# A change to a kernel

A Trainium2 kernel in raw Bass. Each change is traced through the code before it is run; then its result is given, and at the end why.

## The inputs

The reference program's inputs, by name, type and shape:

~~~text
L0_attn_a_x: float32 [8, 256, 128]
L0_attn_a_Wq: float32 [128, 1024]
L0_attn_a_Wk: float32 [128, 1024]
L0_attn_a_Wv: float32 [128, 1024]
L0_attn_a_Wo: float32 [1024, 128]
L0_attn_a_bo: float32 [128]
L0_attn_b_W_in: float32 [772, 128]
L0_attn_b_conv_w: float32 [512, 4]
L0_attn_b_conv_b: float32 [512]
L0_attn_b_dt_bias: float32 [4]
L0_attn_b_A_log: float32 [4]
L0_attn_b_D: float32 [4]
L0_attn_b_norm_w: float32 [256]
L0_attn_b_W_out: float32 [128, 256]
L0_ffn_shared_w1: float32 [512, 128]
L0_ffn_shared_w2: float32 [128, 512]
L0_ffn_experts_w1: float32 [8, 512, 128]
L0_ffn_experts_w2: float32 [8, 128, 512]
L0_ffn_gate_w: float32 [8, 128]
~~~

## The kernel

This version passes the check below. Parts that the changes do not touch are left out, as marked.

~~~python
from contextlib import ExitStack
import numpy as np
import concourse.bass as bass
from concourse import mybir
from concourse.alu_op_type import AluOpType as ALU
F32 = mybir.dt.float32
F32R = mybir.dt.float32r
BF16 = mybir.dt.bfloat16
I32 = mybir.dt.int32
U32 = mybir.dt.uint32
ACT = mybir.ActivationFunctionType
AX = mybir.AxisListType
P = 128
# ... lines 14 to 19 stand in the diff
SCALE = DH ** -0.5
LARGE = 3.0e38
def phase_semaphore(nc, sems, name):
    sems.append(nc.alloc_semaphore(name))
    return sems[-1]
def end_phase(nc, sems):
# ... lines 26 to 31 stand in the diff
    return last
def attention_steps(behind, jobs, ahead):
    s = []
    for p in range(PAIRS):
# ... lines 36 to 47 left out
        if jobs:
            s.append(("k", p))
        if p >= 2:
# ... lines 51 to 56 stand in the diff
    s += v[0] + [("turn", 7), ("values", 6)] + v[1] + [("outT", 5), ("values", 7)]
# ... lines 58 to 64 stand in the diff
            return ctx.enter_context(nc.sbuf_tensor(name, shape, dt))
        def sem(name):
            return phase_semaphore(nc, sems, name)
# ... lines 68 to 74 left out
        ident = sb("ident", [P, P])
# ... lines 76 to 78 left out
        bias = sb("bias", [P, H, QW])
        stats = sb("stats", [P, TB, 6])
        mv = sb("mv", [P, TB, 2])
        veps = sb("veps", [P, TB])
# ... lines 83 to 88 stand in the diff
        S = sb("S", [P, 4, QW])
# ... lines 90 to 95 left out
        bank = [ctx.enter_context(nc.psum_tensor(f"bank{i}", [P, 512], F32)) for i in range(8)]
# ... lines 97 to 114 left out
        consts = sem("consts")
        bias_ok = sem("bias_ok")
        xb_ok = sem("xb_ok")
        mean_ok = sem("mean_ok")
        stat_ok = sem("stat_ok")
# ... lines 120 to 125 stand in the diff
        et_ps = sem("et_ps")
# ... lines 127 to 144 left out
        x_ok = sem("x_ok")
        passed = sem("passed")
# ... lines 147 to 149 left out
        def rows(run, eng):
# ... lines 151 to 155 left out
        with nc.Block() as block:
            @block.sync
            def _(sp):
                x_tiles = dram["x"].rearrange("(t p) d -> p t d", p=P)
                sp.dma_start(X[:, 0:2 * TB, :], x_tiles[:, 0:2 * TB, :]).then_inc(x_in, 16)
                for i, name in enumerate(WEIGHTS):
                    if i >= 2:
                        sp.wait_ge(rest_ok, i - 1)
                    sp.dma_start(w_raw[:, i % 2, :], dram[name]).then_inc(w_in[name], 16)
                    if i == 1:
                        sp.dma_start(wo[:, :], dram["wo"]).then_inc(wo_in, 16)
                        sp.dma_start(X[:, 2 * TB:T, :], x_tiles[:, 2 * TB:T, :]).then_inc(x_rest, 16)
                for name in w:
                    sp.dma_start(w[name][:, :], dram[name]).then_inc(later_in, 16)
                sp.wait_ge(clear_ok, 1)
                for c in range(3):
                    sp.wait_ge(clear_ok, c + 1)
                    for layer in range(LAYERS):
                        sp.dma_start(dram[f"slots{layer}"].rearrange("(c t p) d -> c p t d", p=P, c=3)[c],
                                     clear[:, :, :]).then_inc(cleared, 16)
                sp.wait_ge(later_in, 16 * len(w))
                sp.wait_ge(cleared, 16 * 3 * LAYERS)
            @block.gpsimd
            def _(pool):
                pool.dma_start(bo[:, :], dram["bo"].rearrange("(a d) -> a d", a=1).broadcast_to([P, D]))\
                    .then_inc(bo_in, 16)
                pool.memset(ident[:, :], 1.0).then_inc(consts, 1)
                pool.wait_ge(consts, 1)
# ... lines 184 to 189 stand in the diff
                pool.wait_ge(consts, 6)
# ... lines 191 to 199 left out
                def reciprocal_root(b):
                    pool.wait_ge(var_ok, b + 1)
                    pool.tensor_tensor(rstd[:, :], veps[:, :], half[:, :], ALU.pow).then_inc(rstd_ok, 1)
# ... lines 203 to 208 left out
                def add_bo(b):
                    pool.wait_ge(xn_ok, b + 1)
                    Xb = X[:, bass.ds(b * TB, TB), :]
                    pool.tensor_tensor(Xb, Xb, bo[:, :].rearrange("p (a d) -> p a d", a=1).broadcast_to([P, TB, D]),
                                       ALU.add).then_inc(xb_ok, 1)
# ... lines 214 to 222 stand in the diff
                for c in range(3):
# ... lines 224 to 229 stand in the diff
                    for t in range(TB):
                        dve.bn_stats(stats[:, t, :], X[:, bass.ds(b * TB + t, 1), :]).then_inc(mean_ok, 1)
                    dve.wait_ge(mean_ok, b * 4 + 2)
                    dve.sem_inc(passed, 1)
                    for t in range(TB):
                        dve.bn_aggr(mv[:, t, :], stats[:, t, :]).then_inc(mean_ok, 1)
                    dve.wait_ge(mean_ok, b * 4 + 4)
                    dve.tensor_scalar(veps[:, :], mv[:, :, 1], EPS, None, ALU.add).then_inc(var_ok, 1)
                def row_norm(b):
                    dve.wait_ge(rstd_ok, b + 1)
                    if not (isinstance(b, int) and b == 0):
                        dve.wait_ge(xT_ps, b)
                    for t in range(TB):
# ... lines 243 to 248 stand in the diff
                def k_out(b, p, ps):
# ... lines 250 to 256 left out
                def run(b, steps):
                    for step, p in steps:
# ... lines 259 to 299 left out
                        elif step == "project":
# ... lines 301 to 303 left out
                            Xr = X[:, bass.ds(r * TB, TB), :]
                            dve.tensor_tensor(Xr, O_ps[:, 0:TB * D].rearrange("p (t d) -> p t d", t=TB), Xr,
# ... lines 306 to 311 stand in the diff
                                      ALU.subtract).then_inc(rest_ok, 1)
                dve.wait_ge(x_in, 16)
                row_stats(0)
# ... lines 315 to 324 left out
                row_norm(1)
                for i in range(4):
                    v_out(0, i)
# ... lines 328 to 333 stand in the diff
                    act.wait_ge(q_ps, b * PAIRS + p + 1)
                    act.activation(qT[:, p, :], ps[:, 0:N], ACT.Copy).then_inc(q_ok, 1)
# ... lines 336 to 340 left out
                def xT_out(b):
                    act.wait_ge(xT_ps, b + 1)
                    act.activation(xT[:, 0, :], side[:, 0:N], ACT.Copy).then_inc(xT_ok, 1)
                def weights_lead(i, name):
                    act.wait_ge(w_in[name], 16)
                    act.activation(WEIGHTS[name][:, 0, :], w_raw[:, i % 2, :], ACT.Copy).then_inc(lead_ok, 1)
                def run(b, steps):
                    for step, p in steps:
                        if step == "exps":
                            for h in (2 * p, 2 * p + 1):
# ... lines 351 to 353 left out
                                for q, (c0, c1) in enumerate(((0, P), (P, QW))):
                                    last = act.activation(E[:, h % 4, c0:c1], S[:, h % 4, c0:c1], ACT.Exp,
                                                          bias=low[:, h % 4, q:q + 1], scale=-1.0)
# ... lines 357 to 386 left out
            def _(pe):
# ... lines 388 to 401 left out
                def run(b, steps):
                    behind = ("project", 0) in steps
# ... lines 404 to 516 left out
E_N = 8
HID = 512
HC = HID // P
NSLOT = 2 * B * N // P + E_N - 1
LAYERS = 2
ROW = D + 2
RESULTS = 2 * T * P
def slot_steps(eng, step, end):
# ... lines 525 to 529 left out
    for j in range(35, end):
# ... lines 531 to 550 stand in the diff
        prior = sb("prior", [P, E_N])
        tile_i = sb("tile_i", [1, NSLOT], I32)
        tile_no = sb("tile_no", [1, NSLOT])
        result_i = sb("result_i", [P, T, 2], I32)
# ... lines 555 to 565 left out
        ratio = sb("ratio", [P, T])
        whole = sb("whole", [P, T])
# ... lines 568 to 570 left out
        tiles = sb("tiles", [P, E_N])
# ... lines 572 to 577 left out
        after = sb("after", [1, NSLOT, E_N])
# ... lines 579 to 587 left out
        gate = sb("gate", [P, 4])
# ... lines 589 to 598 stand in the diff
        logit_ps = sem("logit_ps")
# ... lines 600 to 606 left out
        sent = sem("sent")
# ... lines 608 to 618 left out
        h_ok = sem("h_ok")
# ... lines 620 to 625 stand in the diff
        slots, results = dram[f"slots{layer}"], dram[f"results{layer}"]
        J = NSLOT
        def add_results(eng, g, s, done):
            eng.wait_ge(so_ok, GROUPS)
            eng.wait_ge(back[g], 16)
            for k in range(2):
                eng.tensor_tensor(X[:, s, :], X[:, s, :], Y[:, s, k, :], ALU.add).then_inc(done, 1)
                eng.wait_ge(done, 2 * g + k + 1)
        with nc.Block() as block:
            @block.sync
            def _(sp):
                def load(j, n):
                    sp.dma_start(xg[:, n % 4, :], slots[bass.ds(j * P, P), :]).then_inc(xg_in[n % 4], 16)
                def step(j, n):
                    if n + 4 < J:
                        sp.wait_ge(tag_ok, j + 1)
                        load(j + 4, n)
                sp.wait_ge(sent, 16 * 2 * T)
                for j in range(4):
                    load(j, j)
                slot_steps(sp, step, J)
                for n in range(4):
                    sp.wait_ge(y_out[n], 16 * ((J + 3 - n) // 4))
                for g in range(GROUPS):
# ... lines 650 to 670 stand in the diff
                pool.iota(prior_i[:, :], [[-1, E_N]], base=E_N, channel_multiplier=0).then_inc(consts, 1)
# ... lines 672 to 683 stand in the diff
                for t in range(T):
# ... lines 685 to 691 stand in the diff
                    pool.indirect_dma_start(
                        results, bass.IndirectOffsetOnAxis(ap=to[:, n % 4:n % 4 + 1].bitcast(U32), axis=0),
# ... lines 694 to 700 stand in the diff
                def chain(instruction):
                    nonlocal n
                    n += 1
                    instruction.then_inc(stat, 1)
# ... lines 705 to 728 stand in the diff
                for k, choice in enumerate((first, second)):
                    chain(dve.tensor_reduce(best[:, k, :], L[:, :, :], AX.X, ALU.max))
                    chain(dve.tensor_tensor(eq[:, :, :], L[:, :, :], over_experts(best[:, k, :]), ALU.is_equal))
# ... lines 732 to 734 left out
                    if k == 0:
                        chain(dve.scalar_tensor_tensor(out=L[:, :, :], in0=first[:, :, :], scalar=-LARGE,
                                                       in1=L[:, :, :], op0=ALU.mult, op1=ALU.add))
                dve.tensor_tensor(picked[:, T:2 * T, :], first[:, :, :], second[:, :, :], ALU.add)\
                   .then_inc(picked_ok, 1)
# ... lines 740 to 747 stand in the diff
                chain(dve.tensor_scalar(count_i[:, :], bank[5][:, T * E_N:(T + 1) * E_N], float(P - 1), None,
                                        ALU.add))
                chain(dve.tensor_scalar(tiles_i[:, :], count_i[:, :], 7, None, ALU.logical_shift_right))
# ... lines 751 to 772 left out
                def weights(j, n):
# ... lines 774 to 776 left out
                    dve.tensor_copy(up[:, n % 2, :], w["e1"][:, bass.ds(start, HID)]).then_inc(up_ok, 1)
# ... lines 778 to 791 left out
                weights(0, 0)
# ... lines 793 to 806 stand in the diff
                    for c in range(HC):
                        act.wait_ge(sh_ps, g * HC + c + 1)
                        if g >= 2:
                            act.wait_ge(so_ps, g - 1)
                        act.activation(hT_s[:, g % 2, c, :], bank[c][:, :], ACT.Silu).then_inc(sh_ok, 1)
                def step(j, n):
                    if n < J:
                        act.wait_ge(h_ps, j + 1)
                        if n >= 2:
                            act.wait_ge(y_ps, j - 1)
                        act.activation(hT[:, n % 2, :], bank[2 + n % 2][:, :], ACT.Silu).then_inc(h_ok, 1)
                    if n >= 1:
                        act.wait_ge(tag_ok, j)
                        act.wait_ge(y_ps, j)
# ... lines 821 to 826 stand in the diff
                    pe.wait_ge(xT_ok, g + 1)
                    for t in range(GROUP * g, GROUP * g + GROUP):
# ... lines 829 to 839 left out
                def shared_out(g):
# ... lines 841 to 843 left out
                    for t in range(GROUP):
                        for c in range(HC):
# ... lines 846 to 862 stand in the diff
                pe.matmul(bank[5][:, 0:width], below[:, :], flat[:, T * E_N:T * E_N + width], start=True, stop=False)
# ... lines 864 to 871 left out
                def turn_x(j, n):
# ... lines 873 to 875 left out
                    pe.transpose(bank[n % 2][:, 0:P], xg[:, n % 4, 0:D], ident[:, :]).then_inc(xt_ps, 1)
# ... lines 877 to 901 left out
                pe.wait_ge(sh_ok, GROUPS * HC)
                turn_x(0, 0)
                slot_steps(pe, step, J + 1)
NH = 4
# ... lines 906 to 916 stand in the diff
            return ctx.enter_context(nc.sbuf_tensor(f"m_{name}", shape, dt))
        def sem(name):
            return phase_semaphore(nc, sems, f"m_{name}")
# ... lines 920 to 925 left out
        norm_w = sb("norm_w", [P, 2])
# ... lines 927 to 938 stand in the diff
# ... lines 939 to 966 left out
        msq = sb("msq", [P, GT])
        yr = sb("yr", [P, GT])
        yT = sb("yT", [P, 2, GT * P])
        bank = [ctx.enter_context(nc.psum_tensor(f"m_bank{i}", [P, 512], F32)) for i in range(8)]
        w_ok = sem("w_ok")
# ... lines 972 to 982 stand in the diff
# ... lines 983 to 1017 left out
        yr_ok = sem("yr_ok")
# ... lines 1019 to 1021 left out
        x_ok = sem("x_ok")
        with nc.Block() as block:
            @block.sync
            def _(sp):
                for name, tile in (("w_in", w_in), ("conv_w", conv_w), ("conv_b", conv_b), ("norm_w", norm_w),
                                   ("w_out", w_out)):
                    sp.dma_start(tile[:], dram[name]).then_inc(w_ok, 16)
                for name, tile in (("dt_bias", dt_bias), ("a_log", a_log), ("d_skip", d_skip)):
                    sp.dma_start(tile[:, :], dram[name].broadcast_to([P, NH])).then_inc(p_in, 16)
                sp.dma_start(conv_rows[:, :, :], dram["conv_rows"].rearrange("(a k) c -> a k c", a=1)
                             .broadcast_to([P, TAPS, CH])).then_inc(rows_w, 16)
                sp.wait_ge(rows_ok, 1)
                sp.dma_start(dram["cum_rows"], cum_rows[:, :]).then_inc(rows_out, 16)
                sp.wait_ge(rows_out, 16)
                for g in range(G):
                    r = GT * NH
                    sp.dma_start(spread[:, g * r:(g + 1) * r, :],
                                 dram["cum_rows"][g * r:(g + 1) * r, :].rearrange("(a r) l -> a r l", a=1)
                                 .broadcast_to([P, r, P])).then_inc(spread_rest if g else spread_in, 16)
            @block.gpsimd
            def _(pool):
# ... lines 1043 to 1062 stand in the diff
                    last = pool.tensor_tensor(w_taps[:, k, :], w_in[:, 2 * CH:3 * CH], conv_rows[:, k, :], ALU.mult)
# ... lines 1064 to 1066 left out
                def far_exponents(g):
# ... lines 1068 to 1071 left out
                    for q in range(ROWS):
                        near = (g * GT + q * TB) * NH
                        far = near + NH
                        pool.tensor_tensor(decay[:, s, q, 1, :, :], spread[:, far:far + NH, :],
                                           over(to_end[:, near:near + NH], P), ALU.add).then_inc(far_ok, 1)
                def skip(g):
# ... lines 1078 to 1080 left out
                    for t in range(GT):
                        last = pool.tensor_tensor(xskip[:, t, :].rearrange("p (h d) -> p h d", h=NH),
                                                  xs[:, t, :].rearrange("p (h d) -> p h d", h=NH),
                                                  over(d_skip[:, :], HD), ALU.mult)
                    last.then_inc(skip_ok, 1)
                def mean_square(g):
# ... lines 1087 to 1100 stand in the diff
                def chain(instruction):
                    nonlocal n
                    n += 1
                    instruction.then_inc(stat, 1)
# ... lines 1105 to 1127 stand in the diff
                                        every(dt_bias[:, :]), ALU.add))
                chain(dve.tensor_scalar(mag[:, :, :], raw[:, :, :], -1.0, None, ALU.mult))
                dve.tensor_tensor(mag[:, :, :], raw[:, :, :], mag[:, :, :], ALU.max).then_inc(raw_ok, 1)
                dve.wait_ge(small_ok, 2)
                dve.tensor_scalar(onep[:, :, :], small[:, :, :], 1.0, None, ALU.add).then_inc(onep_ok, 1)
# ... lines 1133 to 1196 left out
                def gated(g):
# ... lines 1198 to 1201 left out
                    for q in range(ROWS):
# ... lines 1203 to 1209 left out
                        dve.tensor_tensor(yq, yq, z[:, g * GT + q * TB:g * GT + q * TB + TB, :]
                                          .rearrange("p t c -> p (t c)"), ALU.mult).then_inc(yg_ok, 1)
                def mean_squares(g):
                    dve.wait_ge(ssq_ok, (g + 1) * GT)
                    dve.tensor_scalar(msq[:, :], ssq[:, :], 1.0 / CH, EPS, ALU.mult, ALU.add).then_inc(msq_ok, 1)
                def residual(g):
                    dve.wait_ge(yr_ok, g + 1)
                    dve.wait_ge(o_ps, g + 1)
                    for t in range(GT):
# ... lines 1219 to 1224 stand in the diff
                ends(0, GT * NH)
                near_exponents(0)
                for g in range(G):
                    times_dt(g)
                    products(g)
                    if g == 0:
                        dve.wait_ge(spread_rest, 16 * (G - 1))
                        ends(GT * NH, T * NH)
                    if g + 1 < G:
# ... lines 1234 to 1247 stand in the diff
                act.activation(a_neg[:, :], a_log[:, :], ACT.Exp).then_inc(small_ok, 1)
                act.wait_ge(raw_ok, 1)
                act.activation(small[:, :, :], mag[:, :, :], ACT.Exp, scale=-1.0).then_inc(small_ok, 1)
                act.wait_ge(onep_ok, 1)
                act.activation(log1[:, :, :], onep[:, :, :], ACT.Ln).then_inc(log_ok, 1)
                def taps(g):
                    for c in range(2):
# ... lines 1255 to 1258 left out
                        act.activation(acc[:, c, :], bank[c][:, :], ACT.Identity, bias=conv_b[:, c:c + 1],
                                       scale=conv_w[:, c, TAPS - 1:TAPS]).then_inc(tap_ok, 1)
                def silu(g):
                    for c in (2, 3):
                        act.wait_ge(xbc_ps, g * 4 + c + 1)
                        act.activation(xbc[:, c, :], bank[2 if c == 2 else 7][:, :], ACT.Silu,
                                       bias=conv_b[:, c:c + 1]).then_inc(xbc_ok, 1)
# ... lines 1266 to 1301 left out
                for g in range(G):
# ... lines 1303 to 1305 left out
                    if g + 1 < G:
                        taps(g + 1)
# ... lines 1308 to 1334 stand in the diff
                        pe.matmul(bank[c][:, :], w_in[:, CH + P * c:CH + P * c + P], xg, start=True, stop=True)\
# ... lines 1336 to 1423 left out
def hybrid_kernel(nc, dram, out, phases="afmf"):
    dram = dict(dram)
    for layer in range(LAYERS):
        dram[f"slots{layer}"] = nc.dram_tensor(f"slots{layer}", [NSLOT * P, ROW], F32).ap()
        dram[f"results{layer}"] = nc.dram_tensor(f"results{layer}", [RESULTS + NSLOT * P, D], F32).ap()
    dram["cum_rows"] = nc.dram_tensor("cum_rows", [T * NH, P], F32).ap()
# ... lines 1430 to 1452 stand in the diff
    return {
        "x": c(a("x").reshape(B * N, D)), "wq": c(a("Wq")), "wk": c(a("Wk")), "wv": c(a("Wv")),
# ... lines 1455 to 1467 left out
def kernel(**inputs):
# ... lines 1469 to 1472 left out
    dram = {n[3:]: nc.dram_tensor(n, list(a.shape), F32, kind="ExternalInput").ap() for n, a in arrays.items()}
# ... lines 1474 to 1477 left out
~~~

## The check

Each version is built for the chip and then run in the instruction-level simulator with its race detector on. The run must end, and the outputs must be finite and agree with the reference within bounds. A version can fail by a data race, a semaphore race, a deadlock, NaN or inf, wrong values, a read of memory that it has not written, or a refusal by the build. The simulator fills memory that was never written with NaN and refuses most reads of bytes that still belong to an earlier tile. The race detector takes semaphore waits and drains, with what follows from them, as order. Queue order serves between TensorE's matmuls and transposes, except in the row-tile case below; on another engine it does not order a compute instruction's write after an earlier compute instruction's read, whatever the distance. It also counts as data races, when nothing orders them, two engines on one PSUM bank and 32-partition quadrant, reads included; two matmuls from different row tiles of one tiling mode into one bank and quadrant; and two Pool instructions in which different Q7 cores both read or both write the same 16 partitions, the cores being counted from each operand's start partition. A wait on an engine's compute instruction covers its earlier compute instructions. Most reads of SBUF or PSUM bytes last written under another tensor's name are refused, padding included.

## Change 1, to the kernel above

~~~diff
--- before.py
+++ after.py
@@ -14,6 +14,8 @@
 B, N, D = 8, 256, 128
 T = B * N // P
 TB = N // P
+GROUP = 4
+GROUPS = T // GROUP
 H, DH = 16, 64
 PAIRS = H // 2
 EPS = 1e-5
@@ -26,6 +28,40 @@
     nc.clear_and_free_semaphores(sems)
     nc.all_engine_barrier()
     sems.clear()
+class Norm:
+    def __init__(self, nc, ctx):
+        def sb(name, shape):
+            return ctx.enter_context(nc.sbuf_tensor(f"norm_{name}", shape, F32))
+        self.stats = sb("stats", [P, T, 6])
+        self.mv = sb("mv", [P, T, 2])
+        self.veps = sb("veps", [P, T])
+        self.half = sb("half", [P, T])
+        self.rstd = sb("rstd", [P, T])
+        self.shift = sb("shift", [P, T])
+        self.xn = sb("xn", [P, T, ROW])
+    def statistics(self, dve, X, g, mean_ok):
+        tiles = range(GROUP * g, GROUP * g + GROUP)
+        for t in tiles:
+            dve.bn_stats(self.stats[:, t, :], X[:, t, :]).then_inc(mean_ok, 1)
+        dve.wait_ge(mean_ok, 2 * GROUP * g + GROUP)
+        for t in tiles:
+            dve.bn_aggr(self.mv[:, t, :], self.stats[:, t, :]).then_inc(mean_ok, 1)
+    def roots(self, pool, g, mean_ok, root_ok):
+        s = slice(GROUP * g, GROUP * g + GROUP)
+        pool.wait_ge(mean_ok, 2 * GROUP * (g + 1))
+        pool.tensor_scalar(self.veps[:, s], self.mv[:, s, 1], EPS, None, ALU.add).then_inc(root_ok, 1)
+        pool.wait_ge(root_ok, 3 * g + 1)
+        pool.tensor_tensor(self.rstd[:, s], self.veps[:, s], self.half[:, s], ALU.pow).then_inc(root_ok, 1)
+        pool.wait_ge(root_ok, 3 * g + 2)
+        pool.tensor_tensor(self.shift[:, s], self.mv[:, s, 0], self.rstd[:, s], ALU.mult).then_inc(root_ok, 1)
+    def normalise(self, act, X, g, root_ok, neg_ok, xn_ok):
+        act.wait_ge(root_ok, 3 * (g + 1))
+        s = slice(GROUP * g, GROUP * g + GROUP)
+        act.activation(self.shift[:, s], self.shift[:, s], ACT.Copy, scale=-1.0).then_inc(neg_ok, 1)
+        act.wait_ge(neg_ok, g + 1)
+        for t in range(GROUP * g, GROUP * g + GROUP):
+            act.activation(self.xn[:, t, 0:D], X[:, t, :], ACT.Identity, scale=self.rstd[:, t:t + 1],
+                           bias=self.shift[:, t:t + 1]).then_inc(xn_ok, 1)
 def product(pe, out, lhsT, rhs, start=True, stop=True):
     for i, (a, b) in enumerate(((0, 0), (0, 1), (1, 0))):
         last = pe.matmul(out, lhsT[a], rhs[b], start=start and i == 0, stop=stop and i == 2)
@@ -51,6 +87,8 @@
             s.append(("values", p - 2))
         if p >= 3:
             s.append(("outT", p - 3))
+        if behind and p in (1, 4):
+            s.append(("next_stats" if p == 1 else "next_norm", 0))
         if ahead and p in (3, 5):
             s.append(("stats" if p == 3 else "norm", 0))
     v = [[("v", i)] if jobs else [] for i in range(4)]
@@ -58,7 +96,7 @@
     if not jobs:
         return s + [("outT", 6), ("outT", 7), ("project", 1)]
     return s + v[2] + v[3] + ([("xT", 0)] if ahead else [])
-def attention_phase(nc, sems, dram, X, w):
+def attention_phase(nc, sems, dram, X, w, norm):
     QW = 3 * P
     with ExitStack() as ctx:
         def sb(name, shape, dt=F32):
@@ -83,6 +121,10 @@
         half = sb("half", [P, TB])
         rstd = sb("rstd", [P, TB])
         xn = sb("xn", [P, TB, D])
+        next_stats = sb("next_stats", [P, TB, 6])
+        next_mv = sb("next_mv", [P, TB, 2])
+        next_veps = sb("next_veps", [P, TB])
+        next_rstd = sb("next_rstd", [P, TB])
         qT = sb("qT", [P, PAIRS, N])
         kT = sb("kT", [P, PAIRS, N])
         V = sb("V", [P, TB, H, DH + 1])
@@ -120,6 +162,10 @@
         var_ok = sem("var_ok")
         rstd_ok = sem("rstd_ok")
         xn_ok = sem("xn_ok")
+        next_mean = sem("next_mean")
+        next_var = sem("next_var")
+        next_root = sem("next_root")
+        next_xn = sem("next_xn")
         s_ok = sem("s_ok")
         low_ok = sem("low_ok")
         e_ok = sem("e_ok")
@@ -184,6 +230,7 @@
                 pool.affine_select(out=ident[:, :], in_=ident[:, :], compare_op=ALU.is_equal, fill=0.0,
                                    base=0, pattern=[[-1, P]], channel_multiplier=1).then_inc(consts, 1)
                 pool.memset(half[:, :], -0.5).then_inc(consts, 1)
+                pool.memset(norm.half[:, :], -0.5)
                 pool.memset(V[:, :, :, DH:DH + 1], 1.0).then_inc(consts, 1)
                 pool.iota(rel_i[:, 0:P], [[-1, P]], base=0, channel_multiplier=1).then_inc(consts, 1)
                 pool.iota(rel_i[:, P:QW], [[-1, N]], base=P, channel_multiplier=1).then_inc(consts, 1)
@@ -214,9 +261,21 @@
                 pool.wait_ge(bo_in, 16)
                 for b in range(2):
                     add_bo(b)
-                with pool.Fori(2, B) as b:
-                    reciprocal_root(b)
-                    add_bo(b)
+                def next_reciprocal_root(b):
+                    pool.wait_ge(next_var, b + 1)
+                    if not (isinstance(b, int) and b == 0):
+                        pool.wait_ge(next_xn, b)
+                    pool.tensor_tensor(next_rstd[:, :], next_veps[:, :], half[:, :], ALU.pow)\
+                        .then_inc(next_root, 1)
+                reciprocal_root(2)
+                add_bo(2)
+                next_reciprocal_root(0)
+                reciprocal_root(3)
+                add_bo(3)
+                with pool.Fori(1, B - 3) as b:
+                    next_reciprocal_root(b)
+                    reciprocal_root(b + 3)
+                    add_bo(b + 3)
                 pool.memset(clear[:, :, :], 0.0).then_inc(consts, 1)
                 pool.iota(clear_i[:, :], [[P, NSLOT]], base=RESULTS, channel_multiplier=1).then_inc(consts, 1)
                 pool.wait_ge(consts, 11)
@@ -224,6 +283,8 @@
                     if c:
                         pool.wait_ge(cleared, 16 * LAYERS * c)
                     pool.tensor_copy(clear[:, :, D], clear_i[:, CLEAR * c:CLEAR * c + CLEAR]).then_inc(clear_ok, 1)
+                for b in range(B - 3, B):
+                    next_reciprocal_root(b)
             @block.vector
             def _(dve):
                 def row_stats(b):
@@ -243,6 +304,24 @@
                         last = dve.tensor_scalar(xn[:, t, :], X[:, bass.ds(b * TB + t, 1), :],
                                                  mv[:, t, 0:1], rstd[:, t:t + 1], ALU.subtract, ALU.mult)
                     last.then_inc(xn_ok, 1)
+                def stats_after(b):
+                    dve.wait_ge(x_ok, b + 1)
+                    dve.sem_inc(passed, 1)
+                    for t in range(TB):
+                        dve.bn_stats(next_stats[:, t, :], X[:, bass.ds(b * TB + t, 1), :]).then_inc(next_mean, 1)
+                    dve.wait_ge(next_mean, b * 4 + 2)
+                    dve.sem_inc(passed, 1)
+                    for t in range(TB):
+                        dve.bn_aggr(next_mv[:, t, :], next_stats[:, t, :]).then_inc(next_mean, 1)
+                    dve.wait_ge(next_mean, b * 4 + 4)
+                    dve.tensor_scalar(next_veps[:, :], next_mv[:, :, 1], EPS, None, ALU.add).then_inc(next_var, 1)
+                def norm_after(b):
+                    dve.wait_ge(next_root, b + 1)
+                    for t in range(TB):
+                        last = dve.tensor_scalar(norm.xn[:, bass.ds(b * TB + t, 1), 0:D],
+                                                 X[:, bass.ds(b * TB + t, 1), :], next_mv[:, t, 0:1],
+                                                 next_rstd[:, t:t + 1], ALU.subtract, ALU.mult)
+                    last.then_inc(next_xn, 1)
                 def xT_left(b):
                     dve.wait_ge(xT_ok, b + 1)
                     dve.tensor_tensor(xT[:, 1, :], side[:, 0:N], xT[:, 0, :], ALU.subtract).then_inc(xT_rest, 1)
@@ -306,6 +385,10 @@
                                               ALU.add).then_inc(x_ok, 1)
                         elif step == "xT":
                             xT_left(b + 2)
+                        elif step == "next_stats":
+                            stats_after(b - 1)
+                        elif step == "next_norm":
+                            norm_after(b - 1)
                 def weights_left(i, name):
                     dve.wait_ge(lead_ok, i + 1)
                     dve.tensor_tensor(WEIGHTS[name][:, 1, :], w_raw[:, i % 2, :], WEIGHTS[name][:, 0, :],
@@ -328,6 +411,8 @@
                 xT_left(1)
                 dve.wait_ge(x_rest, 16)
                 rows(run, dve)
+                stats_after(B - 1)
+                norm_after(B - 1)
             @block.scalar
             def _(act):
                 def q_out(b, p, ps):
@@ -531,20 +616,14 @@
         step(j, j)
 def uses_before(j, n):
     return (j - n % 4) * 4
-def ffn_phase(nc, sems, dram, X, w, layer):
-    GROUP = 4
-    GROUPS = T // GROUP
+def ffn_phase(nc, sems, dram, X, w, norm, layer, out=None):
     with ExitStack() as ctx:
         def sb(name, shape, dt=F32):
             return ctx.enter_context(nc.sbuf_tensor(f"f{layer}_{name}", shape, dt))
         def sem(name):
             return phase_semaphore(nc, sems, f"f{layer}_{name}")
-        stats = sb("stats", [P, T, 6])
-        mv = sb("mv", [P, T, 2])
-        veps = sb("veps", [P, T])
-        half = sb("half", [P, T])
-        rstd = sb("rstd", [P, T])
-        xn = sb("xn", [P, 2, T, ROW])
+        xn2 = sb("xn2", [P, T, ROW])
+        rows = (norm.xn, xn2)
         xT = sb("xT", [P, T * P])
         ident = sb("ident", [P, P])
         prior_i = sb("prior_i", [P, E_N], I32)
@@ -589,10 +668,6 @@
         Y = sb("Y", [P, T, 2, D])
         bank = [ctx.enter_context(nc.psum_tensor(f"f{layer}_bank{i}", [P, 512], F32)) for i in range(8)]
         consts = sem("consts")
-        mean_ok = sem("mean_ok")
-        veps_ok = sem("veps_ok")
-        rstd_ok = sem("rstd_ok")
-        xn_ok = sem("xn_ok")
         copied = sem("copied")
         xT_ps = sem("xT_ps")
         xT_ok = sem("xT_ok")
@@ -620,6 +695,11 @@
         y_ps = sem("y_ps")
         y_ok = sem("y_ok")
         back = [sem(f"back{g}") for g in range(GROUPS)]
+        stored = sem("stored")
+        mean_ok = sem("mean_ok")
+        root_ok = sem("root_ok")
+        neg_ok = sem("neg_ok")
+        xn_ok = sem("xn_ok")
         pool_x = sem("pool_x")
         dve_x = sem("dve_x")
         passed = sem("passed")
@@ -650,21 +730,20 @@
                     s = slice(GROUP * g, GROUP * g + GROUP)
                     sp.dma_start(Y[:, s, :, :], results[0:RESULTS, :].rearrange("(p t k) d -> p t k d", p=P, k=2)
                                  [:, s, :, :]).then_inc(back[g], 16)
+                if out is not None:
+                    for g in range(GROUPS):
+                        s = slice(GROUP * g, GROUP * g + GROUP)
+                        sp.wait_ge(pool_x, 2 * (g + 1))
+                        sp.wait_ge(dve_x, 2 * (g + 1))
+                        sp.dma_start(out.rearrange("(t p) d -> p t d", p=P)[:, s, :], X[:, s, :])\
+                          .then_inc(stored, 16)
+                    sp.wait_ge(stored, 16 * GROUPS)
             @block.gpsimd
             def _(pool):
-                pool.memset(half[:, :], -0.5).then_inc(consts, 1)
                 pool.memset(ident[:, :], 1.0).then_inc(consts, 1)
-                pool.wait_ge(consts, 2)
+                pool.wait_ge(consts, 1)
                 pool.affine_select(out=ident[:, :], in_=ident[:, :], compare_op=ALU.is_equal, fill=0.0,
                                    base=0, pattern=[[-1, P]], channel_multiplier=1).then_inc(consts, 1)
-                def reciprocal_root(g):
-                    pool.wait_ge(mean_ok, 2 * GROUP * (g + 1))
-                    s = slice(GROUP * g, GROUP * g + GROUP)
-                    pool.tensor_scalar(veps[:, s], mv[:, s, 1], EPS, None, ALU.add).then_inc(veps_ok, 1)
-                    pool.wait_ge(veps_ok, g + 1)
-                    pool.tensor_tensor(rstd[:, s], veps[:, s], half[:, s], ALU.pow).then_inc(rstd_ok, 1)
-                for g in range(GROUPS):
-                    reciprocal_root(g)
                 pool.memset(below_f[:, :], 1.0).then_inc(consts, 1)
                 pool.memset(ones[:, :], 1.0).then_inc(consts, 1)
                 pool.memset(picked[:, :, :], 0.0).then_inc(consts, 1)
@@ -672,12 +751,13 @@
                 pool.iota(tile_i[:, :], [[1, NSLOT]], base=0, channel_multiplier=0).then_inc(consts, 1)
                 pool.iota(result_i[:, :, :], [[1, 2 * T]], base=0, channel_multiplier=2 * T).then_inc(consts, 1)
                 pool.memset(one8[:, :], 1.0).then_inc(consts, 1)
-                pool.wait_ge(consts, 10)
+                pool.wait_ge(consts, 9)
                 pool.tensor_copy(prior[:, :], prior_i[:, :]).then_inc(consts, 1)
                 pool.affine_select(out=below[:, :], in_=below_f[:, :], compare_op=ALU.is_gt, fill=0.0,
                                    base=0, pattern=[[1, P]], channel_multiplier=-1).then_inc(consts, 1)
                 pool.tensor_copy(tile_no[:, :], tile_i[:, :]).then_inc(consts, 1)
-                pool.tensor_copy(xn[:, :, :, D], result_i[:, :, :].rearrange("p t k -> p k t")).then_inc(consts, 1)
+                for k in range(2):
+                    pool.tensor_copy(rows[k][:, :, D], result_i[:, :, k]).then_inc(consts, 1)
                 pool.wait_ge(consts, 14)
                 pool.wait_ge(copied, GROUPS)
                 pool.wait_ge(slot_ok, 1)
@@ -685,7 +765,7 @@
                     for k in range(2):
                         pool.indirect_dma_start(
                             slots, bass.IndirectOffsetOnAxis(ap=slot_i[:, k, t:t + 1].bitcast(U32), axis=0),
-                            xn[:, k, t, :], None).then_inc(sent, 16)
+                            rows[k][:, t, :], None).then_inc(sent, 16)
                 def step(j, n):
                     pool.wait_ge(y_ok, j + 1)
                     pool.sem_inc(passed, 1)
@@ -694,7 +774,11 @@
                         yo[:, n % 4, :], None).then_inc(y_out[n % 4], 16)
                 slot_steps(pool, step, J)
                 for g in range(GROUPS):
-                    add_results(pool, g, slice(GROUP * g, GROUP * g + 1), pool_x)
+                    add_results(pool, g, slice(GROUP * g, GROUP * g + GROUP // 2), pool_x)
+                    if out is None and g >= 1:
+                        norm.roots(pool, g - 1, mean_ok, root_ok)
+                if out is None:
+                    norm.roots(pool, GROUPS - 1, mean_ok, root_ok)
             @block.vector
             def _(dve):
                 n = 0
@@ -705,24 +789,7 @@
                     dve.wait_ge(stat, n)
                 def over_experts(x):
                     return x.rearrange("p (t a) -> p t a", a=1).broadcast_to([P, T, E_N])
-                def row_stats(g):
-                    for t in range(GROUP * g, GROUP * g + GROUP):
-                        dve.bn_stats(stats[:, t, :], X[:, t, :]).then_inc(mean_ok, 1)
-                    dve.wait_ge(mean_ok, 2 * GROUP * g + GROUP)
-                    for t in range(GROUP * g, GROUP * g + GROUP):
-                        dve.bn_aggr(mv[:, t, :], stats[:, t, :]).then_inc(mean_ok, 1)
-                def row_norm(g):
-                    dve.wait_ge(rstd_ok, g + 1)
-                    for t in range(GROUP * g, GROUP * g + GROUP):
-                        last = dve.tensor_scalar(xn[:, 0, t, 0:D], X[:, t, :], mv[:, t, 0:1], rstd[:, t:t + 1],
-                                                 ALU.subtract, ALU.mult)
-                    last.then_inc(xn_ok, 1)
-                row_stats(0)
-                for g in range(1, GROUPS):
-                    row_stats(g)
-                    row_norm(g - 1)
-                row_norm(GROUPS - 1)
-                dve.wait_ge(consts, 11)
+                dve.wait_ge(consts, 10)
                 dve.wait_ge(logit_ps, 1)
                 pr = prior[:, :].rearrange("p (a e) -> p a e", a=1).broadcast_to([P, T, E_N])
                 chain(dve.tensor_copy(L[:, :, :], bank[4][:, 0:T * E_N].rearrange("p (t e) -> p t e", e=E_N)))
@@ -740,8 +807,8 @@
                 dve.tensor_tensor(gap[:, :], best[:, 1, :], best[:, 0, :], ALU.subtract).then_inc(gap_ok, 1)
                 dve.wait_ge(ratio_ok, 1)
                 chain(dve.tensor_scalar(whole[:, :], ratio[:, :], 1.0, None, ALU.add))
-                chain(dve.reciprocal(xn[:, 0, :, D + 1], whole[:, :]))
-                chain(dve.tensor_tensor(xn[:, 1, :, D + 1], ratio[:, :], xn[:, 0, :, D + 1], ALU.mult))
+                chain(dve.reciprocal(rows[0][:, :, D + 1], whole[:, :]))
+                chain(dve.tensor_tensor(rows[1][:, :, D + 1], ratio[:, :], rows[0][:, :, D + 1], ALU.mult))
                 dve.wait_ge(consts, 14)
                 dve.wait_ge(place_ps, 1)
                 pl = bank[5][:, 0:T * E_N].rearrange("p (t e) -> p t e", e=E_N)
@@ -793,14 +860,18 @@
                 turn_x(0, 0)
                 slot_steps(dve, step, J + 1)
                 for g in range(GROUPS):
-                    add_results(dve, g, slice(GROUP * g + 1, GROUP * g + GROUP), dve_x)
+                    add_results(dve, g, slice(GROUP * g + GROUP // 2, GROUP * g + GROUP), dve_x)
+                    if out is None:
+                        dve.wait_ge(pool_x, 2 * (g + 1))
+                        norm.statistics(dve, X, g, mean_ok)
             @block.scalar
             def _(act):
                 for g in range(GROUPS):
                     act.wait_ge(xT_ps, g + 1)
                     act.activation(xT[:, 512 * g:512 * g + 512], bank[g][:, :], ACT.Copy).then_inc(xT_ok, 1)
+                for g in range(GROUPS):
                     s = slice(GROUP * g, GROUP * g + GROUP)
-                    act.activation(xn[:, 1, s, 0:D], xn[:, 0, s, 0:D], ACT.Copy).then_inc(copied, 1)
+                    act.activation(xn2[:, s, 0:D], norm.xn[:, s, 0:D], ACT.Copy).then_inc(copied, 1)
                 act.wait_ge(gap_ok, 1)
                 act.activation(ratio[:, :], gap[:, :], ACT.Exp).then_inc(ratio_ok, 1)
                 for g in range(GROUPS):
@@ -821,6 +892,9 @@
                         act.activation(yo[:, (n - 1) % 4, :], bank[4 + (n - 1) % 2][:, 0:D], ACT.Copy,
                                        scale=gate[:, (n - 1) % 4:(n - 1) % 4 + 1]).then_inc(y_ok, 1)
                 slot_steps(act, step, J + 1)
+                if out is None:
+                    for g in range(GROUPS):
+                        norm.normalise(act, X, g, root_ok, neg_ok, xn_ok)
             @block.tensor
             def _(pe):
                 def logits(g):
@@ -846,17 +920,16 @@
                             last = pe.matmul(bank[6][:, D * t:D * t + D], hT_s[:, g % 2, c, P * t:P * t + P],
                                              w["s2"][:, D * c:D * c + D], start=(c == 0), stop=(c == HC - 1))
                     last.then_inc(so_ps, 1)
-                pe.wait_ge(consts, 3)
+                pe.wait_ge(consts, 2)
                 for g in range(GROUPS):
-                    pe.wait_ge(xn_ok, g + 1)
                     for t in range(GROUP):
-                        last = pe.transpose(bank[g][:, P * t:P * t + P], xn[:, 0, GROUP * g + t, 0:D], ident[:, :])
+                        last = pe.transpose(bank[g][:, P * t:P * t + P], norm.xn[:, GROUP * g + t, 0:D], ident[:, :])
                     last.then_inc(xT_ps, 1)
                     if g >= 1:
                         logits(g - 1)
                 logits(GROUPS - 1)
                 hidden(0)
-                pe.wait_ge(consts, 12)
+                pe.wait_ge(consts, 11)
                 pe.wait_ge(picked_ok, 1)
                 width = (T + 1) * E_N
                 flat = picked[:, :, :].rearrange("p t e -> p (t e)")
@@ -906,11 +979,10 @@
 HD = 64
 CH = NH * HD
 TAPS = 4
-def mixer_phase(nc, sems, dram, X):
+def mixer_phase(nc, sems, dram, X, norm):
     ROWS = 2
     G = B // ROWS
     GT = ROWS * TB
-    LN = 4
     BLK = 3
     with ExitStack() as ctx:
         def sb(name, shape, dt=F32):
@@ -927,12 +999,6 @@
         w_out = sb("w_out", [P, 2, D])
         conv_rows = sb("conv_rows", [P, TAPS, CH])
         w_taps = sb("w_taps", [P, TAPS, CH])
-        stats = sb("stats", [P, T, 6])
-        mv = sb("mv", [P, T, 2])
-        veps = sb("veps", [P, T])
-        half = sb("half", [P, T])
-        rstd = sb("rstd", [P, T])
-        xn = sb("xn", [P, T, D])
         xT = sb("xT", [P, T * P])
         ident = sb("ident", [P, P])
         upto = sb("upto", [P, P])
@@ -972,11 +1038,11 @@
         p_in = sem("p_in")
         consts = sem("consts")
         mean_ok = sem("mean_ok")
-        veps_ok = sem("veps_ok")
+        root_ok = sem("root_ok")
+        neg_ok = sem("neg_ok")
         stat = sem("stat")
         rows_w = sem("rows_w")
         taps_ok = sem("taps_ok")
-        rstd_ok = sem("rstd_ok")
         xn_ok = sem("xn_ok")
         xT_ps = sem("xT_ps")
         xT_ok = sem("xT_ok")
@@ -1043,20 +1109,13 @@
                 pool.memset(ident[:, :], 1.0).then_inc(consts, 1)
                 pool.memset(upto[:, :], 1.0).then_inc(consts, 1)
                 pool.memset(mask[:, :, :], 1.0).then_inc(consts, 1)
-                pool.memset(half[:, :], -0.5).then_inc(consts, 1)
                 pool.memset(U[:, :, :, 0:TAPS - 1], 0.0).then_inc(consts, 1)
-                pool.wait_ge(consts, 5)
+                pool.wait_ge(consts, 4)
                 pool.affine_select(out=ident[:, :], in_=ident[:, :], compare_op=ALU.is_equal, fill=0.0,
                                    base=0, pattern=[[-1, P]], channel_multiplier=1).then_inc(consts, 1)
                 for tri in (upto[:, :], mask[:, 0, :], mask[:, 2, :]):
                     pool.affine_select(out=tri, in_=tri, compare_op=ALU.is_ge, fill=0.0,
                                        base=0, pattern=[[1, P]], channel_multiplier=-1).then_inc(consts, 1)
-                for g in range(T // LN):
-                    c = slice(LN * g, LN * g + LN)
-                    pool.wait_ge(mean_ok, 2 * LN * (g + 1))
-                    pool.tensor_scalar(veps[:, c], mv[:, c, 1], EPS, None, ALU.add).then_inc(veps_ok, 1)
-                    pool.wait_ge(veps_ok, g + 1)
-                    pool.tensor_tensor(rstd[:, c], veps[:, c], half[:, c], ALU.pow).then_inc(rstd_ok, 1)
                 pool.wait_ge(w_ok, 80)
                 pool.wait_ge(rows_w, 16)
                 for k in range(TAPS):
@@ -1087,14 +1146,17 @@
                     pool.wait_ge(msq_ok, g + 1)
                     if g >= 1:
                         pool.wait_ge(x_ok, g * GT)
-                    pool.tensor_tensor(yr[:, :], msq[:, :], half[:, 0:GT], ALU.pow).then_inc(yr_ok, 1)
+                    pool.tensor_tensor(yr[:, :], msq[:, :], norm.half[:, 0:GT], ALU.pow).then_inc(yr_ok, 1)
                 pool.wait_ge(p_in, 48)
                 far_exponents(0)
                 for g in range(G):
                     skip(g)
                     if g + 1 < G:
                         far_exponents(g + 1)
+                    if g >= 1:
+                        norm.roots(pool, g - 1, mean_ok, root_ok)
                     mean_square(g)
+                norm.roots(pool, G - 1, mean_ok, root_ok)
             @block.vector
             def _(dve):
                 n = 0
@@ -1105,23 +1167,6 @@
                     dve.wait_ge(stat, n)
                 def every(x):
                     return x.rearrange("p (a h) -> p a h", a=1).broadcast_to([P, T, NH])
-                def row_stats(g):
-                    for t in range(LN * g, LN * g + LN):
-                        dve.bn_stats(stats[:, t, :], X[:, t, :]).then_inc(mean_ok, 1)
-                    dve.wait_ge(mean_ok, 2 * LN * g + LN)
-                    for t in range(LN * g, LN * g + LN):
-                        dve.bn_aggr(mv[:, t, :], stats[:, t, :]).then_inc(mean_ok, 1)
-                def row_norm(g):
-                    dve.wait_ge(rstd_ok, g + 1)
-                    for t in range(LN * g, LN * g + LN):
-                        last = dve.tensor_scalar(xn[:, t, :], X[:, t, :], mv[:, t, 0:1], rstd[:, t:t + 1],
-                                                 ALU.subtract, ALU.mult)
-                    last.then_inc(xn_ok, 1)
-                row_stats(0)
-                for g in range(1, T // LN):
-                    row_stats(g)
-                    row_norm(g - 1)
-                row_norm(T // LN - 1)
                 dve.wait_ge(dt_ps, 1)
                 dve.wait_ge(p_in, 48)
                 chain(dve.tensor_tensor(raw[:, :, :], bank[4][:, 0:T * NH].rearrange("p (t h) -> p t h", h=NH),
@@ -1219,6 +1264,7 @@
                         Xt = X[:, g * GT + t, :]
                         dve.scalar_tensor_tensor(out=Xt, in0=bank[6][:, D * t:D * t + D], scalar=yr[:, t:t + 1],
                                                  in1=Xt, op0=ALU.mult, op1=ALU.add).then_inc(x_ok, 1)
+                    dve.wait_ge(x_ok, (g + 1) * GT)
                 dve.wait_ge(w_ok, 80)
                 convolve(0)
                 dve.wait_ge(spread_in, 16)
@@ -1234,14 +1280,16 @@
                         convolve(g + 1)
                     if g >= 1:
                         residual(g - 1)
+                        norm.statistics(dve, X, g - 1, mean_ok)
                     if g + 1 < G:
                         near_exponents(g + 1)
                     gated(g)
                     mean_squares(g)
                 residual(G - 1)
+                norm.statistics(dve, X, G - 1, mean_ok)
             @block.scalar
             def _(act):
-                for g in range(T // LN):
+                for g in range(GROUPS):
                     act.wait_ge(xT_ps, g + 1)
                     act.activation(xT[:, 512 * g:512 * g + 512], bank[g][:, :], ACT.Copy).then_inc(xT_ok, 1)
                 act.wait_ge(p_in, 48)
@@ -1308,27 +1356,29 @@
                         silu(g + 1)
                         decays(g + 1)
                     square(g)
+                    if g >= 1:
+                        norm.normalise(act, X, g - 1, root_ok, neg_ok, xn_ok)
                 turned_y(G - 1)
+                norm.normalise(act, X, G - 1, root_ok, neg_ok, xn_ok)
             @block.tensor
             def _(pe):
-                pe.wait_ge(consts, 9)
+                pe.wait_ge(consts, 8)
                 def raw_dt(g):
                     pe.wait_ge(xT_ok, g + 1)
-                    for t in range(LN * g, LN * g + LN):
+                    for t in range(GROUP * g, GROUP * g + GROUP):
                         last = pe.matmul(bank[4][:, NH * t:NH * t + NH], xT[:, P * t:P * t + P],
                                          w_in[:, 3 * CH:3 * CH + NH], start=True, stop=True)
-                    if g == T // LN - 1:
+                    if g == GROUPS - 1:
                         last.then_inc(dt_ps, 1)
-                for g in range(T // LN):
-                    pe.wait_ge(xn_ok, g + 1)
-                    for t in range(LN):
-                        last = pe.transpose(bank[g][:, P * t:P * t + P], xn[:, LN * g + t, :], ident[:, :])
+                for g in range(GROUPS):
+                    for t in range(GROUP):
+                        last = pe.transpose(bank[g][:, P * t:P * t + P], norm.xn[:, GROUP * g + t, 0:D], ident[:, :])
                     last.then_inc(xT_ps, 1)
                     if g == 0:
                         pe.wait_ge(w_ok, 80)
                     else:
                         raw_dt(g - 1)
-                raw_dt(T // LN - 1)
+                raw_dt(GROUPS - 1)
                 def project_x(g):
                     xg = xT[:, g * ROWS * N:(g + 1) * ROWS * N]
                     for c in range(2):
@@ -1430,23 +1480,24 @@
     with ExitStack() as ctx:
         X = ctx.enter_context(nc.sbuf_tensor("X", [P, T, D], F32))
         w = {n: ctx.enter_context(nc.sbuf_tensor(f"w_{n}", s, F32)) for n, s in W_SHAPES.items()}
-        stored = ctx.enter_context(nc.semaphore("stored"))
+        norm = Norm(nc, ctx)
         layer = 0
         sems = []
-        for phase in phases:
+        for i, phase in enumerate(phases):
             if phase == "a":
-                attention_phase(nc, sems, dram, X, w)
+                attention_phase(nc, sems, dram, X, w, norm)
             elif phase == "f":
-                ffn_phase(nc, sems, dram, X, w, layer)
+                ffn_phase(nc, sems, dram, X, w, norm, layer, out if i == len(phases) - 1 else None)
                 layer += 1
             elif phase == "m":
-                mixer_phase(nc, sems, dram, X)
+                mixer_phase(nc, sems, dram, X, norm)
             end_phase(nc, sems)
-        with nc.Block() as block:
-            @block.sync
-            def _(sp):
-                sp.dma_start(out.rearrange("(t p) d -> p t d", p=P), X[:, :, :]).then_inc(stored, 16)
-                sp.wait_ge(stored, 16)
+        if phases[-1] != "f":
+            with nc.semaphore("stored") as stored, nc.Block() as block:
+                @block.sync
+                def _(sp):
+                    sp.dma_start(out.rearrange("(t p) d -> p t d", p=P), X[:, :, :]).then_inc(stored, 16)
+                    sp.wait_ge(stored, 16)
 def laid_out(i):
     c = np.ascontiguousarray
     a, b, f = (lambda n, k=k: np.asarray(i[k + n]) for k in ("L0_attn_a_", "L0_attn_b_", "L0_ffn_"))
~~~

### Trace

1. Hunks in order.
- Globals: `GROUP = 4`, `GROUPS = 4` (T = 16, TB = 2).
- `Norm`: persistent stats, mv, veps, half, rstd, shift and `xn` [P,16,130], with methods on DVE, Pool and ACT.
- Attention: steps `next_stats` (p=1) and `next_norm` (p=4), `next_*` buffers and four semaphores, and a reordered Pool loop.
- FFN: own norm removed, `rows = (norm.xn, xn2)`, consts renumbered, add split 2+2, statistics, roots and normalise at the tail, output store by group on SP.
- Mixer: own norm removed, consts renumbered, norm interleaved into the group loops.
- Driver: `Norm` created, final store only when the last phase is not "f".

2. Space. `Norm` takes 384+128+4·64+8320 = 9088 bytes. The mixer loses 384+128+192+8192 = 8896, net +192. FFN loses 704 and half of 16640, net +64. Attention grows by 9088 plus about 80. Its total cannot be formed from the printed lines, so it stays a small residue.

3. Attention DVE, new steps. `stats_after(b)` runs in row b+1 and waits `x_ok` >= b+1. For row 1 that is `x_ok` >= 1, which DVE's own project of row 0 increments. Does project precede p=1? The append of ("project", 0) is in lines left out, so this cannot be closed. Lines 36 to 47 stand ahead of the new append within an iteration, so p=0 or p=1 suffices. `next_mean` gains 4 per row: waits b·4+2 and b·4+4 match for b=0 (2, 4), b=4 (18, 20), b=7 (30, 32).

4. Is `next_mv` overwritten while `norm_after` still reads it? Both are on DVE, where queue order is not enough. `norm_after(b-1)` runs in row b at p=4; the project of row b is issued later on DVE and its `x_ok` makes b+1. `dve.wait_ge(x_ok, b + 1)` heads `stats_after(b)` and covers earlier DVE instructions. The tail: `stats_after(7)` waits `x_ok` 8 from ("project", 1) of row 7, after `norm_after(6)`. `next_stats` closes likewise. `next_veps`: DVE waited `next_root` b in `norm_after(b-1)`, so Pool's read is done. `next_rstd`: Pool waits `next_xn` >= b. All four are ordered.

5. Pool order against DVE order. DVE does stats(2), norm(2) in row 0; then row b does stats_after(b-1), stats(b+2), norm_after(b-1), norm(b+2). Pool does root(2), add_bo(2), next_root(0), root(3), add_bo(3), then for b = 1..4 next_root(b), root(b+3), add_bo(b+3). Row 1: add_bo(2) needs norm(2), already done; next_root(0) needs `next_var` 1 from p=1, ahead of norm_after(0). Row 2: next_root(1), root(4). Row 5: next_root(4), root(7). Row 6 has no ahead, and next_root(5) sits after the clear loop, which waits only `cleared`; SP's clearing needs `clear_ok` and weight loads, nothing of rows 6 or 7. No cycle arises.

6. `norm.half` is filled without an increment. `pool.wait_ge(consts, 6)` covers it as an earlier Pool instruction, and it is first read phases later by Pool itself. `norm.xn` columns 0:128 are written for rows 0..7 times two tiles, all 16 tiles before FFN.

7. FFN consts by count: ident 1, select 2, below_f 3, ones 4, picked 5, prior_i 6, tile_i 7, result_i 8, one8 9; prior 10, below 11, tile_no 12, two copies 13 and 14. The waits are 1, 9, 14 (Pool), 10 and 14 (DVE), 2 and 11 (PE). Each names the producer it needs.

8. FFN row data. PE transposes and ACT's `xn2` copy read columns 0:D written last phase. Column D comes from Pool (consts 13, 14), column D+1 from DVE before `slot_ok`. The scatter waits all three: `copied`, consts, `slot_ok`. No column of a sent row is unwritten. PE's banks 0 to 3 stay guarded, since `logits(3)` waits `xT_ok` 4 before `hidden(0)`.

9. FFN tail. Pool adds tiles 4g, 4g+1 and DVE 4g+2, 4g+3; each engine waits its own `done` between k=0 and k=1. `dve.wait_ge(pool_x, 2 * (g + 1))` precedes bn_stats of all four tiles. `mean_ok` is 8g+4 then 8(g+1), as `roots` asks. `root_ok` goes 3g+1, 3g+2, 3g+3, with ACT waiting 3(g+1). `shift` is negated in place, then `neg_ok` g+1 is waited before its use as bias. The operands are fp32 SBUF and [P,1] pointers, legal for ACT, which the Trainium skill describes as scale times input plus bias.

10. Does ACT's overwrite of `norm.xn` race with the scatter DMAs reading it? SP waits `sent` >= 16·2·T before any slot load and before the `back[g]` loads. Pool's add waits `back[g]`, and `root_ok` follows, so normalise comes after every scatter read.

11. Output store in layer 1: SP waits `pool_x` and `dve_x` at 2(g+1), then stores; `stored` reaches 64 and is waited. The four stores share one semaphore but only the full total is waited.

12. Mixer consts: four memsets, then four selects, total 8; PE waits 8. With row_norm gone, DVE gets mask order through `dt_ps`, whose producer PE waited consts 8; ACT through `xT_ps`. Left-out lines may hold other consts waits; beyond Pool's `pool.wait_ge(consts, 4)` none is printed.

13. Mixer deadlock check. For g=1, DVE does residual(0), statistics(0), near_exponents(2), gated(1), mean_squares(1). Pool does skip(1), far_exponents(2), roots(0), mean_square(1). Residual(0) needs `yr_ok` 1 from mean_square(0), earlier on Pool. Roots(0) needs statistics(0), which DVE issues before mean_squares(1). ACT's normalise(0) comes after square(1) and needs only roots(0). Last: mean_square(3), then residual(3), statistics(3), roots(3), normalise(3). It moves forward. The added `dve.wait_ge(x_ok, (g + 1) * GT)` makes bn_stats read finished X.

14. ACT overwriting `norm.xn` in the mixer: PE's transposes read it at the start, and ACT waited `xT_ps` 4 before everything else. That closes the write after read.

15. Weighing. No fault is found in printed lines. The riskiest new access is the reuse of `next_mv` on DVE, closed by `dve.wait_ge(x_ok, b + 1)`. What remains is attention's space and the unseen place of ("project", 0), where a later place would deadlock. The forecast is a pass.

Verdict before the run: it passes the check (chance of passing: 80 in 100).

### Result

The version passed the check.

## Why change 1 passed

A near version deadlocked:

~~~text
DeadlockException: Deadlock detected!
simulate(): machine quiescent with 19 timeline(s) still parked — deadlock:
  The program has branches, so an instruction said to be still to come may never run.
  Core 0: DVE is stuck at I-682 (EventSemaphore, just before kernel.py:304): rstd_ok (Sem118) is 7 and must be >= 8. Everything found on this core that adds to it has run; PL I-145 (TensorTensor, kernel.py:249) is the last in program order.
  Core 0: PE is stuck at I-2460 (Matmult, kernel.py:505): low_ok (Sem125) is 92 and must be >= 93. DVE I-8358 (ISA, kernel.py:347) adds 1 on each pass of its loop, and DVE is stuck in that loop at I-682; 47 more instructions would add to it.
[cut]
~~~

From that version to this one:

~~~diff
--- before.py
+++ after.py
@@ -273,5 +273,5 @@
                 reciprocal_root(3)
                 add_bo(3)
-                with pool.Fori(1, B - 4) as b:
+                with pool.Fori(1, B - 3) as b:
                     next_reciprocal_root(b)
                     reciprocal_root(b + 3)
@@ -284,5 +284,5 @@
                         pool.wait_ge(cleared, 16 * LAYERS * c)
                     pool.tensor_copy(clear[:, :, D], clear_i[:, CLEAR * c:CLEAR * c + CLEAR]).then_inc(clear_ok, 1)
-                for b in range(B - 4, B):
+                for b in range(B - 3, B):
                     next_reciprocal_root(b)
             @block.vector
@@ -1356,7 +1356,7 @@
                         silu(g + 1)
                         decays(g + 1)
+                    square(g)
                     if g >= 1:
                         norm.normalise(act, X, g - 1, root_ok, neg_ok, xn_ok)
-                    square(g)
                 turned_y(G - 1)
                 norm.normalise(act, X, G - 1, root_ok, neg_ok, xn_ok)
~~~

The place easiest to break is Pool's hand-unrolled order in attention. `reciprocal_root(b)` for b = 2 and 3 stands outside the loop, and `with pool.Fori(1, B - 3) as b:` with `reciprocal_root(b + 3)` must supply the rest. With B = 8 the trips are b = 1 to 4, so roots 4 to 7 are issued, together with `add_bo(4)` to `add_bo(7)`. The tail `range(B - 3, B)` issues `next_reciprocal_root` 5, 6 and 7, following the loop's 1 to 4 and the unrolled 0.

The near version ended the loop at `B - 4`, so b ran 1 to 3 and the last root was `reciprocal_root(6)`. Its tail `range(B - 4, B)` made up the missing `next_reciprocal_root(4)` but nothing made up `reciprocal_root(7)`. `row_norm(7)` waits `dve.wait_ge(rstd_ok, b + 1)`, which is 8. The message says `rstd_ok` is 7, must be >= 8, and that every instruction adding to it has run. PE's wait on `low_ok` follows, since DVE is stuck inside the loop that raises it.

The rule comes from the code and the message: each wait's count needs that many increments issued. The DVE and Pool orders then agree row by row, with `next_root(b - 1)` ahead of `root(b + 2)` on both.

On a chip. No chip run of this version is shown, and a pass in the simulator leaves that open.

The trace in hindsight. The forecast was right. Step 5 decided it: it ran b = 1 to 4 and reached "Row 5: next_root(4), root(7)", the very increment whose absence stops the near version. Step 6 says that `norm.half` is first read phases later, when the FFN phase right after attention already reads it in `norm.roots`. Step 3 rested on left-out lines for where `("project", 0)` is appended, and step 5 took "Row 6 has no ahead" without a printed line for it. The pass settles for the simulator the two doubts of step 15, attention's space and the place of `("project", 0)`. Step 15 named `next_mv` as the riskiest access; the near run points instead at the loop bound.

To carry over. When a loop is partly unrolled and carries two call sequences at different offsets, list the index each call gets on the first and last trip and in the tail, and compare the total of each with the largest wait on its semaphore.
